# A change to a kernel

A Trainium2 kernel in raw Bass. Each change is traced through the code before it is run; then its result is given, and at the end why.

## The inputs

From the reference program:

~~~python
kernel_name = 'mk_prb_d2_jaxref_r8_0c3c84'
~~~

The reference program's inputs, by name, type and shape:

~~~text
L0_attn_x: float32 [8, 512, 128]
L0_attn_Q: float32 [64, 128, 16]
L0_attn_K: float32 [64, 128, 16]
L0_attn_V: float32 [64, 128, 16]
L0_attn_W: float32 [128, 64, 16]
L0_ffn_router_weight: float32 [32, 128]
L0_ffn_e_score_bias: float32 [32]
L0_ffn_gate_up_proj: float32 [32, 128, 128]
L0_ffn_down_proj: float32 [32, 128, 64]
L0_ffn_shared_gate_w: float32 [128, 128]
L0_ffn_shared_up_w: float32 [128, 128]
L0_ffn_shared_down_w: float32 [128, 128]
L1_attn_norm_w: float32 [128]
L1_attn_Wq: float32 [128, 128]
L1_attn_Wk: float32 [128, 64]
L1_attn_Wv: float32 [128, 64]
L1_attn_Wo: float32 [128, 128]
L1_attn_gate: float32 []
L1_attn_log_temperature: float32 []
L1_ffn_qweights: int32 [6, 128, 128]
L1_ffn_scales: float32 [6, 128, 8]
L1_ffn_biases: float32 [6, 128]
L1_ffn_lora_a: float32 [6, 32, 128]
L1_ffn_lora_b: float32 [6, 128, 32]
L1_ffn_ln_gamma: float32 [3, 128]
L1_ffn_ln_beta: float32 [3, 128]
~~~

## The kernel

This version passes the check below. Parts that the changes do not touch are left out, as marked.

~~~python
from contextlib import ExitStack
import concourse.bass as bass
from concourse import mybir
F32 = mybir.dt.float32
F32R = mybir.dt.float32r
BF16 = mybir.dt.bfloat16
I32 = mybir.dt.int32
U32 = mybir.dt.uint32
ACT = mybir.ActivationFunctionType
ALU = mybir.AluOpType
AX = mybir.AxisListType.X
P = 128
B, T, D = 8, 512, 128
TILES = T // P
H0, DQ = 16, 64
PAIRS = H0 // 2
E, I, TOPK = 32, 64, 6
UNITS = 1 + E // 2
H1, KV1, HD1 = 4, 2, 32
QKV1 = (H1 + 2 * KV1) * HD1
R, GROUP, NLIN = 32, 16, 6
BLOCKS = NLIN // 2
EPS = 1e-5
EPS_RMS = 1e-6
EPS_L2 = 1e-12
NORM_MIN = 1e-12
NEG = -1e30
GONE = -3e38
TAKEN = 3e38
SCALE0 = (DQ / D) / DQ
OUT0 = 1.0 / H0
G = 4
ROUNDS0 = B * PAIRS
TT = B * TILES
LNS = 1 + BLOCKS
STEPS = BLOCKS * G
CHUNKS = [[(0, 3, 0)], [(1, 3, 0)], [(0, 2, 0), (0, 0, 384)], [(1, 2, 0), (1, 0, 384)], [(0, 1, 0)], [(1, 1, 0)]]
NCH = len(CHUNKS)
SLOT = {3: 0, 2: 1, 0: 2, 1: 3}
PROB = {3: 0, 2: 512, 0: 896, 1: 1024}
HALF = 1280
def split_matmul(nc, out, lhs, rhs, start, stop, **kw):
    (lh, ll), (rh, rl) = lhs, rhs
    nc.tensor.matmul(out, lh, rh, start=start, stop=False, **kw)
    nc.tensor.matmul(out, lh, rl, start=False, stop=False, **kw)
    return nc.tensor.matmul(out, ll, rh, start=False, stop=stop, **kw)
class Chain:
    def __init__(self, eng, sem, base):
        self.eng, self.sem, self.base, self.n = eng, sem, base, 0
    def step(self, ins):
        ins.then_inc(self.sem, 1)
        self.n += 1
        self.eng.wait_ge(self.sem, self.base + self.n)
        return self
def build(nc, a, out_dram):
    with ExitStack() as ctx:
        def sb(name, shape, dt=F32):
            return ctx.enter_context(nc.sbuf_tensor(name, shape, dt))
        def sem(name):
            return ctx.enter_context(nc.semaphore(name))
        x_all = sb("x_all", [P, B, TILES, D])
        wraw = sb("wraw", [P, UNITS, 2 * P])
        wqkv_raw = wraw[:, 0:12, :].rearrange("p u n -> p (u n)")
        wqkv_hi = sb("wqkv_hi", [P, 3, PAIRS, P], F32R)
        wqkv_lo = sb("wqkv_lo", [P, 3, PAIRS, P], F32R)
        gu_hi = sb("gu_hi", [P, UNITS, 2 * P], F32R)
        gu_lo = sb("gu_lo", [P, UNITS, 2 * P], F32R)
# ... lines 68 to 70 left out
        ebias = sb("ebias", [P, E])
# ... lines 72 to 76 left out
        lin = sb("lin", [P, NLIN, D])
# ... lines 78 to 93 left out
        xn = sb("xn", [P, TILES, D])
        xt_hi = sb("xt_hi", [P, T], F32R)
        xt_lo = sb("xt_lo", [P, T], F32R)
        wst_hi = sb("wst_hi", [P, 2, P], F32R)
        wst_lo = sb("wst_lo", [P, 2, P], F32R)
        wv_hi = sb("wv_hi", [P, P], F32R)
        wv_lo = sb("wv_lo", [P, P], F32R)
        qk_hi = sb("qk_hi", [P, 2, T], F32R)
        qk_lo = sb("qk_lo", [P, 2, T], F32R)
        v0 = sb("v0", [P, TILES, P])
# ... lines 104 to 109 left out
        comb3 = sb("comb3", [P, TT, P], BF16)
# ... lines 111 to 113 left out
        rsmall = sb("rsmall", [P, 2, TT])
        top8 = sb("top8", [P, TT, 8])
# ... lines 116 to 118 left out
        flat_pt = pt[:, :, :, :, :].rearrange("p h j t q -> p (h j t q)")
        flat_yt = yt[:, :, :].rearrange("p n t -> p (n t)")
        qw = probs[:, 0:NLIN * D].rearrange("p (n d) -> p n d", n=NLIN).bitcast(I32)
        qs = probs[:, HALF:HALF + NLIN * D].rearrange("p (n d) -> p n d", n=NLIN)
        logits, rl, rexp, comb = (flat_yt[:, n * TT * E:(n + 1) * TT * E].rearrange("p (t e) -> p t e", e=E) for n in range(4))
        logits_b = logits.rearrange("p (b t) e -> p b t e", t=TILES)
        xn_setup = [flat_pt[:, s * T:(s + 1) * T].rearrange("p (t d) -> p t d", t=TILES) for s in range(2)]
        xt_setup = [flat_pt[:, (2 + s) * T:(3 + s) * T] for s in range(2)]
        corr = flat_pt[:, 4 * T:4 * T + TT * (E + 2)].rearrange("p (t e) -> p t e", e=E + 2)
        left = flat_pt[:, 0:TT * (E + 2)].rearrange("p (t e) -> p t e", e=E + 2)
        sg = probs[:, 0:2 * T].rearrange("p (s t) -> p s t", s=2)
        hm = probs[:, 2 * T:4 * T].rearrange("p (s t) -> p s t", s=2)
        room = [gu_hi[:, :, :].bitcast(F32).rearrange("p u n -> p (u n)"), gu_lo[:, :, :].bitcast(F32).rearrange("p u n -> p (u n)"),
                flat_yt, wraw[:, :, :].rearrange("p u n -> p (u n)")]
        def rows(v):
            return v.rearrange("p (t n) -> p t n", t=TILES)
# ... lines 135 to 141 left out
        QK = (H1 + KV1) * HD1
# ... lines 143 to 145 left out
        psum = ctx.enter_context(nc.psum_tensor("psum", [P, 8, 512], F32))
        bank = [psum[:, i, :] for i in range(8)]
        score_bank = bank[0:3]
        turn_bank = bank[3:5]
        Q0, Q1, Y = bank[5], bank[6], bank[7]
        ACC = Y
        UNIT_BANKS = [bank[0:3], [bank[3], bank[4], bank[6]]]
        x_loaded = sem("x_loaded")
        qkvw_loaded = sem("qkvw_loaded")
        guw_loaded = sem("guw_loaded")
        w_loaded = sem("w_loaded")
        const_ready = sem("const_ready")
        pool_setup = sem("pool_setup")
        hi_setup = sem("hi_setup")
        lo_setup = sem("lo_setup")
        xt_copied = sem("xt_copied")
        dve_setup = sem("dve_setup")
        act_setup = sem("act_setup")
        lora_done = sem("lora_done")
        dve_chain = sem("dve_chain")
        var_ready = sem("var_ready")
        rstd_ready = sem("rstd_ready")
        row_ready = sem("row_ready")
# ... lines 169 to 172 left out
        rl_ready = sem("rl_ready")
        rexp_done = sem("rexp_done")
        comb_ready = sem("comb_ready")
        combt_done = sem("combt_done")
        combt_ready = sem("combt_ready")
        wst_ready = sem("wst_ready")
        wv_ready = sem("wv_ready")
        qk_done = sem("qk_done")
        qk_hi_ready = sem("qk_hi_ready")
        qk_lo_ready = sem("qk_lo_ready")
        v_done = sem("v_done")
        v_ready = sem("v_ready")
        scored = sem("scored")
        max_ready = sem("max_ready")
        exp_done = sem("exp_done")
# ... lines 188 to 223 left out
        def wait_alone(eng, s, value):
            eng.wait_ge(s, value)
            eng.sem_inc(waits_over, 1)
        x_v = a["x"].rearrange("b (t p) d -> b p t d", p=P)
        out_v = out_dram.rearrange("b (t p) d -> b p t d", p=P)
        GROUPS = B // G
        X_LOADS = 16 * (B + 1)
# ... lines 231 to 254 left out
        W_LOADS = 16 * len(small_loads)
        @block.gpsimd
        def _(pool):
# ... lines 258 to 285 left out
            def stage_qk(n, p):
                pool.tensor_copy(wst_hi[:, :, :], wqkv_hi[:, 0:2, p, :]).then_inc(wst_ready, 1)
                pool.tensor_copy(wst_lo[:, :, :], wqkv_lo[:, 0:2, p, :]).then_inc(wst_ready, 1)
# ... lines 289 to 296 left out
            def stage_gu(n, u, s):
                pool.tensor_copy(gst_hi[:, s, :], gu_hi[:, u, :]).then_inc(gst_ready, 1)
                pool.tensor_copy(gst_lo[:, s, :], gu_lo[:, u, :]).then_inc(gst_ready, 1)
            def stage_first(b):
                stage_qk(b * PAIRS, 0)
                wait_alone(pool, qk_done, (b * PAIRS + 1) * 2)
                stage_qk(b * PAIRS + 1, 1)
            def first_layer(b):
                with pool.Fori(0, PAIRS - 2) as p:
                    divide_by_sums(b * PAIRS + p)
                    wait_alone(pool, qk_done, (b * PAIRS + p) * 2 + 4)
                    stage_qk(b * PAIRS + p + 2, p + 2)
                for s in range(2):
                    divide_by_sums(b * PAIRS + PAIRS - 2 + s)
                    stage_gu(b * UNITS + s, s, s)
                wait_alone(pool, gu_done, b * UNITS + 1)
                stage_gu(b * UNITS + 2, 2, 0)
                with pool.Fori(0, (UNITS - 3) // 2) as i:
                    for s in range(2):
                        wait_alone(pool, gu_done, b * UNITS + i * 2 + s + 2)
                        stage_gu(b * UNITS + i * 2 + s + 3, i * 2 + (s + 3), (s + 1) % 2)
            pool.wait_ge(lo_setup, 2)
            pool.wait_ge(hi_setup, 2)
            stage_first(0)
            with pool.Fori(0, B - 1) as b:
                first_layer(b)
                stage_first(b + 1)
# ... lines 324 to 326 left out
                def inv_sqrt(n, g):
                    pool.wait_ge(var_ready, q * LNS * G + n + 2)
                    s = slice(g * TILES, (g + 1) * TILES)
                    pool.tensor_tensor(rstd[:, s], var[:, s], mhalf[:, s], ALU.pow).then_inc(rstd_ready, 1)
# ... lines 331 to 348 left out
        def _(act):
# ... lines 350 to 353 left out
            with act.Fori(0, B // 2) as i:
                for s in range(2):
                    act.wait_ge(tr_done, i * 2 + s + 1)
                    act.activation(xt_setup[s], bank[s], ACT.Copy).then_inc(xt_copied, 1)
            act.wait_ge(guw_loaded, 16)
            act.activation(gu_hi[:, :, :], wraw[:, :, :], ACT.Copy).then_inc(hi_setup, 1)
            act.wait_ge(rl_ready, 1)
            act.activation(rexp, rl, ACT.Exp).then_inc(rexp_done, 1)
            act.wait_ge(w_loaded, W_LOADS)
            act.activation(w_out0[:, :, :], w_out0[:, :, :], ACT.Copy, scale=OUT0).then_inc(act_setup, 1)
            act.activation(wqkv1[:, :], wqkv1[:, :], ACT.Copy, scale=norm_w[:, 0:1]).then_inc(act_setup, 1)
            act.activation(wo1[:, :], wo1[:, :], ACT.Copy, scale=gate1[:, 0:1]).then_inc(act_setup, 1)
            act.activation(temp1[:, 1:2], temp1[:, 0:1], ACT.Exp).then_inc(act_setup, 1)
            def copy_xt(n):
                act.wait_ge(tr_done, n + (B + 1))
                act.activation(xt_hi[:, :], Q0, ACT.Copy).then_inc(xt_hi_ready, 1)
            def stage_v(p):
                act.activation(wv_hi[:, :], wqkv_hi[:, 2, p, :], ACT.Copy).then_inc(wv_ready, 1)
                act.activation(wv_lo[:, :], wqkv_lo[:, 2, p, :], ACT.Copy).then_inc(wv_ready, 1)
            def exps(rnd, middle=None):
                for c in range(NCH):
                    act.wait_ge(max_ready, rnd * NCH + c + 1)
                    for h, t, o in CHUNKS[c]:
                        w = P * (t + 1)
                        s = slice(SLOT[t], SLOT[t] + 1)
                        last = act.activation(probs[:, h * HALF + PROB[t]:h * HALF + PROB[t] + w], score_bank[c % 3][:, o:o + w],
                                              ACT.Exp, bias=mneg[:, h, s], accum_out=rsum[:, h, s])
                    last.then_inc(exp_done, 1)
                    if c == 2 and middle is not None:
                        middle()
            def values(n, p):
                copy_v(n)
                stage_v(p)
            def copy_v(n):
                act.wait_ge(v_done, n + 1)
                act.activation(v0[:, :, :].rearrange("p t n -> p (t n)"), Q0, ACT.Copy).then_inc(v_ready, 1)
            def split_qk(n, scale):
                act.wait_ge(qk_done, n * 2 + 1)
                act.activation(qk_hi[:, 0, :], Q0, ACT.Copy, scale=scale).then_inc(qk_hi_ready, 1)
                act.wait_ge(qk_done, n * 2 + 2)
                act.activation(qk_hi[:, 1, :], Q1, ACT.Copy).then_inc(qk_hi_ready, 1)
            def copy_y(n, dst):
                act.wait_ge(y_done, n + 1)
                act.activation(dst, Y, ACT.Copy).then_inc(y_ready, 1)
            def silu(n, s, wait_buffer):
                act.wait_ge(gu_done, n + 1)
                if wait_buffer:
                    act.wait_ge(hm_ready, n - 1)
                act.activation(sg[:, s, :], UNIT_BANKS[s][0], ACT.Silu).then_inc(silu_done, 1)
            def store_rows(n, src):
                act.activation(x_all[:, n, :, :].rearrange("p t d -> p (t d)"), src, ACT.Copy).then_inc(rows_ready, 1)
            def first_pair(b):
                copy_xt(b)
                split_qk(b * PAIRS, SCALE0)
                act.wait_ge(combt_done, b + 1)
                act.activation(combt[:, :], bank[4].bitcast(BF16)[:, 0:T], ACT.Copy).then_inc(combt_ready, 1)
                stage_v(0)
                exps(b * PAIRS)
                split_qk(b * PAIRS + 1, SCALE0)
            def first_layer(b):
                with act.Fori(0, PAIRS - 2) as p:
                    pair = b * PAIRS + p
                    exps(pair + 1, lambda: values(pair, p + 1))
                    split_qk(pair + 2, SCALE0)
                    copy_y(pair, yt[:, p, :])
                pair = b * PAIRS + PAIRS - 1
                exps(pair, lambda: values(pair - 1, PAIRS - 1))
                copy_y(pair - 1, yt[:, PAIRS - 2, :])
                copy_v(pair)
                act.wait_ge(turned, pair * NCH + NCH)
                silu(b * UNITS, 0, False)
                copy_y(pair, yt[:, PAIRS - 1, :])
                silu(b * UNITS + 1, 1, False)
                silu(b * UNITS + 2, 0, True)
                with act.Fori(0, (UNITS - 3) // 2) as i:
                    for s in range(2):
                        silu(b * UNITS + i * 2 + (s + 3), (s + 1) % 2, True)
            def take_rows(b):
                act.wait_ge(acc_done, b + 1)
                store_rows(b, ACC)
            first_pair(0)
            with act.Fori(0, B - 1) as b:
                first_layer(b)
                first_pair(b + 1)
                take_rows(b)
            first_layer(B - 1)
            take_rows(B - 1)
# ... lines 441 to 455 left out
                def take_ffn(g):
                    act.wait_ge(ffn_done, n0 + g + 1)
                    act.activation(xn1[g].rearrange("p t d -> p (t d)"), bank[g], ACT.Copy).then_inc(ffn_ready, 1)
# ... lines 459 to 464 left out
                def take_rows1(g):
                    act.wait_ge(rows_done, n0 + g + 1)
                    store_rows(n0 + g, Q0)
# ... lines 468 to 476 left out
        GROUP_LINKS = (2 * LNS + 4) * G
        @block.vector
        def _(dve):
# ... lines 480 to 488 left out
            def norm_rows(b, dst):
                for t in range(TILES):
                    last = dve.tensor_scalar(dst[:, t, :], x_all[:, b, t, :], mv_b[:, b, t, 0:1], rstd_b[:, b, t:t + 1],
                                             ALU.subtract, ALU.mult)
                last.then_inc(row_ready, 1)
            def take_logits(b, s):
                dve.wait_ge(logits_done, b + 1)
                dve.tensor_copy(logits_b[:, b, :, :], bank[2 + s][:, 0:TILES * E].rearrange("p (t e) -> p t e", e=E)).then_inc(dve_chain, 1)
            for s in range(2):
                dve.wait_ge(rstd_ready, s + 1)
                norm_rows(s, xn_setup[s])
            dve.wait_ge(hi_setup, 1)
            dve.tensor_tensor(wqkv_lo[:, :, :, :].rearrange("p a b n -> p (a b n)"), wqkv_raw,
                              wqkv_hi[:, :, :, :].rearrange("p a b n -> p (a b n)").bitcast(F32), ALU.subtract).then_inc(lo_setup, 1)
            dve.wait_ge(rstd_ready, B)
            with dve.Fori(0, B // 2 - 1) as i:
                for s in range(2):
                    take_logits(i * 2 + s, s)
                    norm_rows(i * 2 + (s + 2), xn_setup[s])
            for s in range(2):
                take_logits(B - 2 + s, s)
            chain.n += B
            dve.wait_ge(dve_chain, chain.n)
            def over_experts(v):
                return v.unsqueeze(2).to_broadcast([P, TT, E])
            sm, ri = rsmall[:, 0, :], rsmall[:, 1, :]
            chain.step(dve.tensor_reduce(sm, logits, AX, ALU.max, negate=True))
            dve.tensor_tensor(rl, logits, over_experts(sm), ALU.add).then_inc(rl_ready, 1)
            dve.wait_ge(hi_setup, 2)
            dve.tensor_tensor(gu_lo[:, :, :], wraw[:, :, :], gu_hi[:, :, :].bitcast(F32), ALU.subtract).then_inc(lo_setup, 1)
            dve.wait_ge(w_loaded, W_LOADS)
            dve.wait_ge(rexp_done, 1)
            chain.step(dve.tensor_reduce(sm, rexp, AX, ALU.add))
            chain.step(dve.reciprocal(ri, sm))
            chain.step(dve.tensor_tensor(rl, rexp, over_experts(ri), ALU.mult))
            chain.step(dve.tensor_tensor(corr[:, :, 0:E], rl, ebias[:, :].unsqueeze(1).to_broadcast([P, TT, E]), ALU.add))
            for t in range(TT):
                last = dve.max(top8[:, t, :], corr[:, t, 0:E])
            chain.step(last)
            chain.step(dve.memset(top8[:, :, TOPK:8], GONE))
            dve.wait_ge(const_ready, 1)
            for t in range(TT):
                last = dve.match_replace(left[:, t, :], top8[:, t, :], corr[:, t, :], TAKEN)
            chain.step(last)
            chain.step(dve.tensor_tensor(comb, left[:, :, 0:E], corr[:, :, 0:E], ALU.not_equal))
            chain.step(dve.tensor_tensor(comb, comb, rl, ALU.mult))
            chain.step(dve.tensor_reduce(sm, comb, AX, ALU.add))
            chain.step(dve.tensor_scalar(sm, sm, NORM_MIN, None, ALU.max))
            chain.step(dve.reciprocal(ri, sm))
            chain.step(dve.tensor_tensor(comb, comb, over_experts(ri), ALU.mult))
            chain.step(dve.tensor_copy(comb3[:, :, 0:E], comb))
            chain.step(dve.tensor_tensor(comb, comb, comb3[:, :, 0:E], ALU.subtract))
            chain.step(dve.tensor_copy(comb3[:, :, E:2 * E], comb))
            dve.tensor_tensor(comb3[:, :, 2 * E:3 * E], comb, comb3[:, :, E:2 * E], ALU.subtract).then_inc(comb_ready, 1)
            dve.tensor_copy(lin[:, :, :], qw).then_inc(dve_setup, 1)
            dve.wait_ge(dve_setup, 1)
            dve.tensor_scalar(lin[:, :, :], lin[:, :, :], 1.0 / 7.5, -1.0, ALU.mult, ALU.add).then_inc(dve_setup, 1)
            dve.wait_ge(dve_setup, 2)
            dve.tensor_tensor(lin[:, :, :], lin[:, :, :], qs, ALU.mult).then_inc(dve_setup, 1)
            dve.wait_ge(dve_setup, 3)
            dve.wait_ge(lora_done, 1)
            lin_v = lin[:, :, :].rearrange("p i o -> p (i o)")
            dve.tensor_tensor(lin_v[:, 0:512], lin_v[:, 0:512], bank[4], ALU.add).then_inc(dve_setup, 1)
            dve.tensor_tensor(lin_v[:, 512:768], lin_v[:, 512:768], bank[5][:, 0:256], ALU.add).then_inc(dve_setup, 1)
            def split_xt(b):
                dve.wait_ge(xt_hi_ready, b + 1)
                dve.tensor_tensor(xt_lo[:, :], Q0, xt_hi[:, :].bitcast(F32), ALU.subtract).then_inc(xt_lo_ready, 1)
            def split_qk(n, scale):
                dve.wait_ge(qk_hi_ready, n * 2 + 1)
                dve.scalar_tensor_tensor(qk_lo[:, 0, :], Q0, scale, qk_hi[:, 0, :].bitcast(F32),
                                         ALU.mult, ALU.subtract).then_inc(qk_lo_ready, 1)
                dve.wait_ge(qk_hi_ready, n * 2 + 2)
                dve.tensor_tensor(qk_lo[:, 1, :], Q1, qk_hi[:, 1, :].bitcast(F32), ALU.subtract).then_inc(qk_lo_ready, 1)
# ... lines 562 to 566 left out
            def row_maxima(rnd, c):
                dve.wait_ge(scored, rnd * NCH + c + 1)
                for h, t, o in CHUNKS[c]:
                    last = dve.tensor_reduce(mneg[:, h, SLOT[t]:SLOT[t] + 1], score_bank[c % 3][:, o:o + P * (t + 1)], AX, ALU.max, negate=True)
                last.then_inc(max_ready, 1)
            def invert_sums(rnd, c):
                dve.wait_ge(exp_done, rnd * NCH + c + 1)
                h, s = CHUNKS[c][0][0], SLOT[CHUNKS[c][0][1]]
                s = slice(s, s + len(CHUNKS[c]))
                dve.reciprocal(rinv[:, h, s], rsum[:, h, s]).then_inc(rinv_ready, 1)
            LAG = 2
            def attend(turn, score):
                for c in range(NCH):
                    if turn is not None:
                        take_turned(turn, c)
                    if score is not None:
                        row_maxima(score, c)
                        if c >= LAG:
                            invert_sums(score, c - LAG)
                if score is not None:
                    for c in range(NCH - LAG, NCH):
                        invert_sums(score, c)
            def hidden(n, s, wait_buffer):
                dve.wait_ge(silu_done, n + 1)
                dve.tensor_tensor(sg[:, s, :], sg[:, s, :], UNIT_BANKS[s][1], ALU.mult).then_inc(su_done, 1)
                dve.wait_ge(su_done, n + 1)
                if wait_buffer is not None:
                    dve.wait_ge(down_done, wait_buffer)
                dve.tensor_tensor(hm[:, s, :], sg[:, s, :], UNIT_BANKS[s][2], ALU.mult).then_inc(hm_ready, 1)
            def first_pair(b):
                split_xt(b)
                split_qk(b * PAIRS, SCALE0)
                attend(None, b * PAIRS)
                split_qk(b * PAIRS + 1, SCALE0)
            def first_layer(b, last=False):
                with dve.Fori(0, PAIRS - 2) as p:
                    pair = b * PAIRS + p
                    attend(pair, pair + 1)
                    split_qk(pair + 2, SCALE0)
                pair = b * PAIRS + PAIRS - 1
                attend(pair - 1, pair)
                attend(pair, None)
                for u in range(3):
                    hidden(b * UNITS + u, u % 2, b * UNITS + 1 if u == 2 else None)
                if not last:
                    wait_alone(dve, tr_done, b + (B + 1))
                    norm_rows(b + 1, xn)
                with dve.Fori(0, (UNITS - 3) // 2) as i:
                    for s in range(2):
                        hidden(b * UNITS + i * 2 + (s + 3), (s + 1) % 2, b * UNITS + i * 2 + (s + 2))
            norm_rows(0, xn)
            first_pair(0)
            with dve.Fori(0, B - 1) as b:
                first_layer(b)
                first_pair(b + 1)
# ... lines 622 to 663 left out
                def add_hidden(i):
                    k, g = i // G, i % G
                    dve.wait_ge(f_done, n0 * (BLOCKS - 1) + i + 1)
                    dve.scalar_tensor_tensor(ht[g], bank[g], bias_col[:, 2 * k + 1:2 * k + 2], ht[g], ALU.add, ALU.add).then_inc(h_ready, 1)
# ... lines 668 to 698 left out
        def _(pe):
            mm = nc.tensor.matmul
            K = dict(skip_group_check=True)
            def transpose_rows(dst, src):
                for t in range(TILES):
                    last = nc.tensor.transpose(dst[:, t * P:(t + 1) * P], src[:, t, :], ident[:, :])
                return last
            pe.wait_ge(const_ready, 1)
            def turn_rows(b, s):
                pe.wait_ge(row_ready, b + 1)
                transpose_rows(bank[s], xn_setup[s]).then_inc(tr_done, 1)
            def router_logits(b, s):
                pe.wait_ge(xt_copied, b + 1)
                for t in range(TILES):
                    last = mm(bank[2 + s][:, t * E:(t + 1) * E], xt_setup[s][:, t * P:(t + 1) * P], rw_raw[:, :], start=True, stop=True)
                last.then_inc(logits_done, 1)
# ... lines 715 to 721 left out
            router_logits(B - 1, 1)
            pe.wait_ge(w_loaded, W_LOADS)
            for i in range(NLIN):
                o = psum[:, 4:6, :].rearrange("p b n -> p (b n)")[:, i * D:(i + 1) * D]
                last = mm(o, la[:, i, :], lb[:, i, :], start=True, stop=True)
            last.then_inc(lora_done, 1)
            pe.wait_ge(act_setup, 4)
            pe.wait_ge(comb_ready, 1)
            pe.wait_ge(dve_setup, 5)
            pe.wait_ge(lo_setup, 2)
            def project_qk(n):
                pe.wait_ge(wst_ready, n * 2 + 2)
                for i, rb in enumerate((Q0, Q1)):
                    split_matmul(nc, rb, (wst_hi[:, i, :], wst_lo[:, i, :]), (xt_hi[:, :], xt_lo[:, :]), True, True).then_inc(qk_done, 1)
            def project_v(n):
                pe.wait_ge(wv_ready, n * 2 + 2)
                for t in range(TILES):
                    c = slice(t * P, (t + 1) * P)
                    last = split_matmul(nc, Q0[:, c], (xt_hi[:, c], xt_lo[:, c]), (wv_hi[:, :], wv_lo[:, :]), True, True)
                last.then_inc(v_done, 1)
            def score_chunk(rnd, c, head_rows, first_round):
                if c >= 3 or not first_round:
                    pe.wait_ge(exp_done, rnd * NCH + (c - 2))
                sc = score_bank[c % 3]
                for i, (h, t, o) in enumerate(CHUNKS[c]):
                    r = head_rows[h]
                    w = P * (t + 1)
                    qs_, ks = slice(t * P, (t + 1) * P), slice(0, w)
                    split_matmul(nc, sc[:, o:o + w], (qk_hi[r, 0, qs_], qk_lo[r, 0, qs_]), (qk_hi[r, 1, ks], qk_lo[r, 1, ks]), i == 0, False, **K)
                    last = mm(sc[:, o + w - P:o + w], identb[:, :], causal[:, :], start=False, stop=True, **K)
                last.then_inc(scored, 1)
            def turn_chunk(rnd, c):
                pe.wait_ge(normed, rnd * NCH + c + 1)
                if c >= 2:
                    pe.wait_ge(pt_ready, rnd * NCH + (c - 1))
                for h, t, o in CHUNKS[c]:
                    for j in range(t + 1):
                        s = h * HALF + PROB[t] + j * P
                        last = nc.tensor.transpose(turn_bank[c % 2][:, o + j * P:o + (j + 1) * P], probs[:, s:s + P], ident[:, :])
                last.then_inc(turned, 1)
            def attend(turn, score, head_rows, qk, first_round=False, middle=None, ahead=None):
                for c in range(NCH):
                    if turn is not None and not (c == 0 and ahead is not None):
                        turn_chunk(turn, c)
                    if score is not None:
                        if c == 0:
                            pe.wait_ge(qk_lo_ready, qk * 2 + 2)
                        score_chunk(score, c, head_rows, first_round)
                    if c == 0 and ahead is not None:
                        ahead()
                        turn_chunk(turn, c)
                    if c == 2 and middle is not None:
                        middle()
# ... lines 775 to 783 left out
            def weigh_pair(n):
                pe.wait_ge(v_ready, n + 1)
                weigh_values(n, lambda k, h: v0[:, k, h * DQ:(h + 1) * DQ], DQ, 0)
# ... lines 787 to 794 left out
            def unit_down(u, n, s):
                pe.wait_ge(hm_ready, n + 1)
                for t in range(TILES):
                    last = mm(ACC[:, t * P:(t + 1) * P], hm[:, s, t * P:(t + 1) * P], down[:, u, :], start=False, stop=False, **K)
                return last.then_inc(down_done, 1)
            def project_out(t):
                for p in range(PAIRS):
                    last = mm(ACC[:, t * P:(t + 1) * P], yt[:, p, t * P:(t + 1) * P], w_out0[:, p, :], start=False, stop=False, **K)
                return last
            def first_rows(b):
                pe.wait_ge(row_ready, b + (B + 1))
                transpose_rows(Q0, xn).then_inc(tr_done, 1)
            def first_projection(b):
                for t in range(TILES):
                    last = nc.tensor.transpose(bank[4].bitcast(BF16)[:, t * P:(t + 1) * P], comb3_b[:, b, t, :], identb[:, :])
                last.then_inc(combt_done, 1)
                pe.wait_ge(xt_lo_ready, b + 1)
                project_qk(b * PAIRS)
            def first_scores(b, chunks):
                for c in chunks:
                    if c == 0:
                        pe.wait_ge(qk_lo_ready, b * PAIRS * 2 + 2)
                    score_chunk(b * PAIRS, c, ROWS0, True)
            def first_layer(b):
                with pe.Fori(0, PAIRS - 2) as p:
                    pair = b * PAIRS + p
                    attend(pair, pair + 1, ROWS0, pair + 1, middle=lambda: project_v(pair))
                    wait_alone(pe, v_ready, pair + 1)
                    project_qk(pair + 2)
                    weigh_pair(pair)
                pair = b * PAIRS + PAIRS - 1
                attend(pair - 1, pair, ROWS0, pair, middle=lambda: project_v(pair - 1))
                weigh_pair(pair - 1)
                project_v(pair)
                for c in range(3):
                    turn_chunk(pair, c)
                wait_alone(pe, exp_done, pair * NCH + NCH)
                wait_alone(pe, combt_ready, b + 1)
                project_unit(0, b * UNITS, 0, False)
                for c in range(3, NCH):
                    turn_chunk(pair, c)
                weigh_pair(pair)
                project_unit(1, b * UNITS + 1, 1, False)
                pe.wait_ge(y_ready, pair + 1)
                mm(ACC, ident[:, :], x_all[:, b, :, :].rearrange("p t d -> p (t d)"), start=True, stop=False, **K)
                unit_down(0, b * UNITS, 0)
                project_unit(2, b * UNITS + 2, 0, True)
                unit_down(1, b * UNITS + 1, 1)
                with pe.Fori(0, (UNITS - 3) // 2) as i:
                    for s in range(2):
                        n = b * UNITS + i * 2 + (s + 3)
                        project_unit(i * 2 + (s + 3), n, (s + 1) % 2, True)
                        unit_down(i * 2 + (s + 2), n - 1, s % 2)
            def last_unit(b):
                unit_down(UNITS - 1, b * UNITS + UNITS - 1, (UNITS - 1) % 2)
            first_rows(0)
            first_projection(0)
            first_scores(0, range(NCH))
            project_qk(1)
            with pe.Fori(0, B - 1) as b:
                first_layer(b)
                first_rows(b + 1)
                project_out(0)
                last_unit(b)
                first_projection(b + 1)
                project_out(1)
                first_scores(b + 1, range(3))
                project_out(2)
                first_scores(b + 1, range(3, NCH))
                project_qk((b + 1) * PAIRS + 1)
                project_out(3).then_inc(acc_done, 1)
            first_layer(B - 1)
            last_unit(B - 1)
            for t in range(TILES):
                last = project_out(t)
            last.then_inc(acc_done, 1)
            with pe.Fori(0, GROUPS) as q:
                n0 = q * G
                for g in range(G):
                    pe.wait_ge(row_ready, n0 + 2 * B + g + 1)
# ... lines 875 to 949 left out
def kernel(**inputs):
# ... lines 951 to 955 left out
    def heads_first(w):
        return w.transpose(1, 2, 0).reshape(D, H0 * DQ)
# ... lines 958 to 986 left out
    for name, v in lay.items():
        v = _np.ascontiguousarray(v)
        arrays[f"in_{name}"] = v
        args[name] = nc.dram_tensor(f"in_{name}", v.shape, _mybir.dt.from_np(v.dtype), kind="ExternalInput").ap()
    out = nc.dram_tensor("out_rows", (B, T, D), F32, kind="ExternalOutput").ap()
# ... lines 992 to 995 left out
~~~

## The check

Each version is built for the chip and then run in the instruction-level simulator with its race detector on. The run must end, and the outputs must be finite and agree with the reference within bounds. A version can fail by a data race, a semaphore race, a deadlock, NaN or inf, wrong values, a read of memory that it has not written, or a refusal by the build. The simulator fills memory that was never written with NaN and refuses most reads of bytes that still belong to an earlier tile.

## Change 1, to the kernel above

~~~diff
--- before.py
+++ after.py
@@ -36,6 +36,8 @@
 STEPS = BLOCKS * G
 CHUNKS = [[(0, 3, 0)], [(1, 3, 0)], [(0, 2, 0), (0, 0, 384)], [(1, 2, 0), (1, 0, 384)], [(0, 1, 0)], [(1, 1, 0)]]
 NCH = len(CHUNKS)
+VHALVES = H0 * DQ // 512
+FILLS = TILES * VHALVES
 SLOT = {3: 0, 2: 1, 0: 2, 1: 3}
 PROB = {3: 0, 2: 512, 0: 896, 1: 1024}
 HALF = 1280
@@ -96,8 +98,6 @@
         xt_lo = sb("xt_lo", [P, T], F32R)
         wst_hi = sb("wst_hi", [P, 2, P], F32R)
         wst_lo = sb("wst_lo", [P, 2, P], F32R)
-        wv_hi = sb("wv_hi", [P, P], F32R)
-        wv_lo = sb("wv_lo", [P, P], F32R)
         qk_hi = sb("qk_hi", [P, 2, T], F32R)
         qk_lo = sb("qk_lo", [P, 2, T], F32R)
         v0 = sb("v0", [P, TILES, P])
@@ -126,6 +126,9 @@
         xt_setup = [flat_pt[:, (2 + s) * T:(3 + s) * T] for s in range(2)]
         corr = flat_pt[:, 4 * T:4 * T + TT * (E + 2)].rearrange("p (t e) -> p t e", e=E + 2)
         left = flat_pt[:, 0:TT * (E + 2)].rearrange("p (t e) -> p t e", e=E + 2)
+        lora = flat_pt[:, 4 * T + TT * (E + 2):4 * T + TT * (E + 2) + NLIN * D]
+        v_all = wraw[:, :, :].rearrange("p u n -> p (u n)")[:, 0:TILES * H0 * DQ].rearrange("p (t n) -> p t n", t=TILES)
+        v_pairs = v_all.rearrange("p t (n m) -> p t n m", m=P)
         sg = probs[:, 0:2 * T].rearrange("p (s t) -> p s t", s=2)
         hm = probs[:, 2 * T:4 * T].rearrange("p (s t) -> p s t", s=2)
         room = [gu_hi[:, :, :].bitcast(F32).rearrange("p u n -> p (u n)"), gu_lo[:, :, :].bitcast(F32).rearrange("p u n -> p (u n)"),
@@ -159,9 +162,10 @@
         hi_setup = sem("hi_setup")
         lo_setup = sem("lo_setup")
         xt_copied = sem("xt_copied")
-        dve_setup = sem("dve_setup")
         act_setup = sem("act_setup")
         lora_done = sem("lora_done")
+        lora_taken = sem("lora_taken")
+        lin_ready = sem("lin_ready")
         dve_chain = sem("dve_chain")
         var_ready = sem("var_ready")
         rstd_ready = sem("rstd_ready")
@@ -176,11 +180,11 @@
         combt_done = sem("combt_done")
         combt_ready = sem("combt_ready")
         wst_ready = sem("wst_ready")
-        wv_ready = sem("wv_ready")
         qk_done = sem("qk_done")
         qk_hi_ready = sem("qk_hi_ready")
         qk_lo_ready = sem("qk_lo_ready")
         v_done = sem("v_done")
+        v_taken = sem("v_taken")
         v_ready = sem("v_ready")
         scored = sem("scored")
         max_ready = sem("max_ready")
@@ -315,9 +319,20 @@
                     for s in range(2):
                         wait_alone(pool, gu_done, b * UNITS + i * 2 + s + 2)
                         stage_gu(b * UNITS + i * 2 + s + 3, i * 2 + (s + 3), (s + 1) % 2)
+            pool.wait_ge(lo_setup, 1)
+            stage_qk(0, 0)
+            pool.wait_ge(hi_setup, 2)
+            pool.tensor_tensor(gu_lo[:, :, :], wraw[:, :, :], gu_hi[:, :, :].bitcast(F32), ALU.subtract).then_inc(lo_setup, 1)
+            pool.wait_ge(w_loaded, W_LOADS)
+            setup.step(pool.tensor_copy(lin[:, :, :], qw))
+            setup.step(pool.tensor_scalar(lin[:, :, :], lin[:, :, :], 1.0 / 7.5, -1.0, ALU.mult, ALU.add))
+            setup.step(pool.tensor_tensor(lin[:, :, :], lin[:, :, :], qs, ALU.mult))
+            pool.wait_ge(lora_taken, 2)
+            pool.tensor_tensor(lin[:, :, :].rearrange("p i o -> p (i o)"), lin[:, :, :].rearrange("p i o -> p (i o)"), lora,
+                               ALU.add).then_inc(lin_ready, 1)
+            pool.wait_ge(qk_done, 2)
+            stage_qk(1, 1)
             pool.wait_ge(lo_setup, 2)
-            pool.wait_ge(hi_setup, 2)
-            stage_first(0)
             with pool.Fori(0, B - 1) as b:
                 first_layer(b)
                 stage_first(b + 1)
@@ -355,21 +370,19 @@
                 for s in range(2):
                     act.wait_ge(tr_done, i * 2 + s + 1)
                     act.activation(xt_setup[s], bank[s], ACT.Copy).then_inc(xt_copied, 1)
-            act.wait_ge(guw_loaded, 16)
-            act.activation(gu_hi[:, :, :], wraw[:, :, :], ACT.Copy).then_inc(hi_setup, 1)
-            act.wait_ge(rl_ready, 1)
-            act.activation(rexp, rl, ACT.Exp).then_inc(rexp_done, 1)
             act.wait_ge(w_loaded, W_LOADS)
             act.activation(w_out0[:, :, :], w_out0[:, :, :], ACT.Copy, scale=OUT0).then_inc(act_setup, 1)
             act.activation(wqkv1[:, :], wqkv1[:, :], ACT.Copy, scale=norm_w[:, 0:1]).then_inc(act_setup, 1)
             act.activation(wo1[:, :], wo1[:, :], ACT.Copy, scale=gate1[:, 0:1]).then_inc(act_setup, 1)
             act.activation(temp1[:, 1:2], temp1[:, 0:1], ACT.Exp).then_inc(act_setup, 1)
+            act.wait_ge(lora_done, 1)
+            act.activation(lora[:, 0:512], bank[6], ACT.Copy).then_inc(lora_taken, 1)
+            act.activation(lora[:, 512:NLIN * D], bank[7][:, 0:NLIN * D - 512], ACT.Copy).then_inc(lora_taken, 1)
+            act.wait_ge(guw_loaded, 16)
+            act.activation(gu_hi[:, :, :], wraw[:, :, :], ACT.Copy).then_inc(hi_setup, 1)
             def copy_xt(n):
                 act.wait_ge(tr_done, n + (B + 1))
                 act.activation(xt_hi[:, :], Q0, ACT.Copy).then_inc(xt_hi_ready, 1)
-            def stage_v(p):
-                act.activation(wv_hi[:, :], wqkv_hi[:, 2, p, :], ACT.Copy).then_inc(wv_ready, 1)
-                act.activation(wv_lo[:, :], wqkv_lo[:, 2, p, :], ACT.Copy).then_inc(wv_ready, 1)
             def exps(rnd, middle=None):
                 for c in range(NCH):
                     act.wait_ge(max_ready, rnd * NCH + c + 1)
@@ -381,12 +394,13 @@
                     last.then_inc(exp_done, 1)
                     if c == 2 and middle is not None:
                         middle()
-            def values(n, p):
-                copy_v(n)
-                stage_v(p)
-            def copy_v(n):
-                act.wait_ge(v_done, n + 1)
-                act.activation(v0[:, :, :].rearrange("p t n -> p (t n)"), Q0, ACT.Copy).then_inc(v_ready, 1)
+            def take_values(b):
+                for f in range(FILLS):
+                    t, half = f // VHALVES, f % VHALVES
+                    act.wait_ge(v_done, b * FILLS + f + 1)
+                    act.activation(v_all[:, t, half * 512:(half + 1) * 512], bank[3 + f % 2], ACT.Copy).then_inc(v_taken, 1)
+            def stage_v(n, p):
+                act.activation(v0[:, :, :], v_pairs[:, :, p, :], ACT.Copy).then_inc(v_ready, 1)
             def split_qk(n, scale):
                 act.wait_ge(qk_done, n * 2 + 1)
                 act.activation(qk_hi[:, 0, :], Q0, ACT.Copy, scale=scale).then_inc(qk_hi_ready, 1)
@@ -402,24 +416,25 @@
                 act.activation(sg[:, s, :], UNIT_BANKS[s][0], ACT.Silu).then_inc(silu_done, 1)
             def store_rows(n, src):
                 act.activation(x_all[:, n, :, :].rearrange("p t d -> p (t d)"), src, ACT.Copy).then_inc(rows_ready, 1)
-            def first_pair(b):
-                copy_xt(b)
-                split_qk(b * PAIRS, SCALE0)
+            def copy_combt(b):
                 act.wait_ge(combt_done, b + 1)
                 act.activation(combt[:, :], bank[4].bitcast(BF16)[:, 0:T], ACT.Copy).then_inc(combt_ready, 1)
-                stage_v(0)
+            def first_pair(b):
+                take_values(b)
+                stage_v(b * PAIRS, 0)
                 exps(b * PAIRS)
                 split_qk(b * PAIRS + 1, SCALE0)
             def first_layer(b):
                 with act.Fori(0, PAIRS - 2) as p:
                     pair = b * PAIRS + p
-                    exps(pair + 1, lambda: values(pair, p + 1))
+                    exps(pair + 1)
                     split_qk(pair + 2, SCALE0)
                     copy_y(pair, yt[:, p, :])
+                    stage_v(pair + 1, p + 1)
                 pair = b * PAIRS + PAIRS - 1
-                exps(pair, lambda: values(pair - 1, PAIRS - 1))
+                exps(pair)
                 copy_y(pair - 1, yt[:, PAIRS - 2, :])
-                copy_v(pair)
+                stage_v(pair, PAIRS - 1)
                 act.wait_ge(turned, pair * NCH + NCH)
                 silu(b * UNITS, 0, False)
                 copy_y(pair, yt[:, PAIRS - 1, :])
@@ -431,9 +446,18 @@
             def take_rows(b):
                 act.wait_ge(acc_done, b + 1)
                 store_rows(b, ACC)
+            copy_xt(0)
+            act.wait_ge(rl_ready, 1)
+            act.activation(rexp, rl, ACT.Exp).then_inc(rexp_done, 1)
+            split_qk(0, SCALE0)
+            act.wait_ge(lo_setup, 2)
             first_pair(0)
+            copy_combt(0)
             with act.Fori(0, B - 1) as b:
                 first_layer(b)
+                copy_xt(b + 1)
+                split_qk((b + 1) * PAIRS, SCALE0)
+                copy_combt(b + 1)
                 first_pair(b + 1)
                 take_rows(b)
             first_layer(B - 1)
@@ -494,62 +518,6 @@
             def take_logits(b, s):
                 dve.wait_ge(logits_done, b + 1)
                 dve.tensor_copy(logits_b[:, b, :, :], bank[2 + s][:, 0:TILES * E].rearrange("p (t e) -> p t e", e=E)).then_inc(dve_chain, 1)
-            for s in range(2):
-                dve.wait_ge(rstd_ready, s + 1)
-                norm_rows(s, xn_setup[s])
-            dve.wait_ge(hi_setup, 1)
-            dve.tensor_tensor(wqkv_lo[:, :, :, :].rearrange("p a b n -> p (a b n)"), wqkv_raw,
-                              wqkv_hi[:, :, :, :].rearrange("p a b n -> p (a b n)").bitcast(F32), ALU.subtract).then_inc(lo_setup, 1)
-            dve.wait_ge(rstd_ready, B)
-            with dve.Fori(0, B // 2 - 1) as i:
-                for s in range(2):
-                    take_logits(i * 2 + s, s)
-                    norm_rows(i * 2 + (s + 2), xn_setup[s])
-            for s in range(2):
-                take_logits(B - 2 + s, s)
-            chain.n += B
-            dve.wait_ge(dve_chain, chain.n)
-            def over_experts(v):
-                return v.unsqueeze(2).to_broadcast([P, TT, E])
-            sm, ri = rsmall[:, 0, :], rsmall[:, 1, :]
-            chain.step(dve.tensor_reduce(sm, logits, AX, ALU.max, negate=True))
-            dve.tensor_tensor(rl, logits, over_experts(sm), ALU.add).then_inc(rl_ready, 1)
-            dve.wait_ge(hi_setup, 2)
-            dve.tensor_tensor(gu_lo[:, :, :], wraw[:, :, :], gu_hi[:, :, :].bitcast(F32), ALU.subtract).then_inc(lo_setup, 1)
-            dve.wait_ge(w_loaded, W_LOADS)
-            dve.wait_ge(rexp_done, 1)
-            chain.step(dve.tensor_reduce(sm, rexp, AX, ALU.add))
-            chain.step(dve.reciprocal(ri, sm))
-            chain.step(dve.tensor_tensor(rl, rexp, over_experts(ri), ALU.mult))
-            chain.step(dve.tensor_tensor(corr[:, :, 0:E], rl, ebias[:, :].unsqueeze(1).to_broadcast([P, TT, E]), ALU.add))
-            for t in range(TT):
-                last = dve.max(top8[:, t, :], corr[:, t, 0:E])
-            chain.step(last)
-            chain.step(dve.memset(top8[:, :, TOPK:8], GONE))
-            dve.wait_ge(const_ready, 1)
-            for t in range(TT):
-                last = dve.match_replace(left[:, t, :], top8[:, t, :], corr[:, t, :], TAKEN)
-            chain.step(last)
-            chain.step(dve.tensor_tensor(comb, left[:, :, 0:E], corr[:, :, 0:E], ALU.not_equal))
-            chain.step(dve.tensor_tensor(comb, comb, rl, ALU.mult))
-            chain.step(dve.tensor_reduce(sm, comb, AX, ALU.add))
-            chain.step(dve.tensor_scalar(sm, sm, NORM_MIN, None, ALU.max))
-            chain.step(dve.reciprocal(ri, sm))
-            chain.step(dve.tensor_tensor(comb, comb, over_experts(ri), ALU.mult))
-            chain.step(dve.tensor_copy(comb3[:, :, 0:E], comb))
-            chain.step(dve.tensor_tensor(comb, comb, comb3[:, :, 0:E], ALU.subtract))
-            chain.step(dve.tensor_copy(comb3[:, :, E:2 * E], comb))
-            dve.tensor_tensor(comb3[:, :, 2 * E:3 * E], comb, comb3[:, :, E:2 * E], ALU.subtract).then_inc(comb_ready, 1)
-            dve.tensor_copy(lin[:, :, :], qw).then_inc(dve_setup, 1)
-            dve.wait_ge(dve_setup, 1)
-            dve.tensor_scalar(lin[:, :, :], lin[:, :, :], 1.0 / 7.5, -1.0, ALU.mult, ALU.add).then_inc(dve_setup, 1)
-            dve.wait_ge(dve_setup, 2)
-            dve.tensor_tensor(lin[:, :, :], lin[:, :, :], qs, ALU.mult).then_inc(dve_setup, 1)
-            dve.wait_ge(dve_setup, 3)
-            dve.wait_ge(lora_done, 1)
-            lin_v = lin[:, :, :].rearrange("p i o -> p (i o)")
-            dve.tensor_tensor(lin_v[:, 0:512], lin_v[:, 0:512], bank[4], ALU.add).then_inc(dve_setup, 1)
-            dve.tensor_tensor(lin_v[:, 512:768], lin_v[:, 512:768], bank[5][:, 0:256], ALU.add).then_inc(dve_setup, 1)
             def split_xt(b):
                 dve.wait_ge(xt_hi_ready, b + 1)
                 dve.tensor_tensor(xt_lo[:, :], Q0, xt_hi[:, :].bitcast(F32), ALU.subtract).then_inc(xt_lo_ready, 1)
@@ -574,6 +542,61 @@
                 h, s = CHUNKS[c][0][0], SLOT[CHUNKS[c][0][1]]
                 s = slice(s, s + len(CHUNKS[c]))
                 dve.reciprocal(rinv[:, h, s], rsum[:, h, s]).then_inc(rinv_ready, 1)
+            for s in range(2):
+                dve.wait_ge(rstd_ready, s + 1)
+                norm_rows(s, xn_setup[s])
+            dve.wait_ge(hi_setup, 1)
+            dve.tensor_tensor(wqkv_lo[:, :, :, :].rearrange("p a b n -> p (a b n)"), wqkv_raw,
+                              wqkv_hi[:, :, :, :].rearrange("p a b n -> p (a b n)").bitcast(F32), ALU.subtract).then_inc(lo_setup, 1)
+            dve.wait_ge(rstd_ready, B)
+            with dve.Fori(0, B // 2 - 1) as i:
+                for s in range(2):
+                    take_logits(i * 2 + s, s)
+                    norm_rows(i * 2 + (s + 2), xn_setup[s])
+            for s in range(2):
+                take_logits(B - 2 + s, s)
+            chain.n += B
+            dve.wait_ge(dve_chain, chain.n)
+            norm_rows(0, xn)
+            def over_experts(v):
+                return v.unsqueeze(2).to_broadcast([P, TT, E])
+            sm, ri = rsmall[:, 0, :], rsmall[:, 1, :]
+            chain.step(dve.tensor_reduce(sm, logits, AX, ALU.max, negate=True))
+            dve.tensor_tensor(rl, logits, over_experts(sm), ALU.add).then_inc(rl_ready, 1)
+            split_xt(0)
+            dve.wait_ge(rexp_done, 1)
+            chain.step(dve.tensor_reduce(sm, rexp, AX, ALU.add))
+            chain.step(dve.reciprocal(ri, sm))
+            split_qk(0, SCALE0)
+            chain.step(dve.tensor_tensor(rl, rexp, over_experts(ri), ALU.mult))
+            dve.wait_ge(w_loaded, W_LOADS)
+            chain.step(dve.tensor_tensor(corr[:, :, 0:E], rl, ebias[:, :].unsqueeze(1).to_broadcast([P, TT, E]), ALU.add))
+            for t in range(TT):
+                last = dve.max(top8[:, t, :], corr[:, t, 0:E])
+            chain.step(last)
+            for c in range(3):
+                row_maxima(0, c)
+            chain.step(dve.memset(top8[:, :, TOPK:8], GONE))
+            dve.wait_ge(const_ready, 1)
+            for t in range(TT):
+                last = dve.match_replace(left[:, t, :], top8[:, t, :], corr[:, t, :], TAKEN)
+            chain.step(last)
+            for c in range(3):
+                row_maxima(0, c + 3)
+                invert_sums(0, c)
+            chain.step(dve.tensor_tensor(comb, left[:, :, 0:E], corr[:, :, 0:E], ALU.not_equal))
+            chain.step(dve.tensor_tensor(comb, comb, rl, ALU.mult))
+            chain.step(dve.tensor_reduce(sm, comb, AX, ALU.add))
+            chain.step(dve.tensor_scalar(sm, sm, NORM_MIN, None, ALU.max))
+            chain.step(dve.reciprocal(ri, sm))
+            chain.step(dve.tensor_tensor(comb, comb, over_experts(ri), ALU.mult))
+            for c in range(3, NCH):
+                invert_sums(0, c)
+            split_qk(1, SCALE0)
+            chain.step(dve.tensor_copy(comb3[:, :, 0:E], comb))
+            chain.step(dve.tensor_tensor(comb, comb, comb3[:, :, 0:E], ALU.subtract))
+            chain.step(dve.tensor_copy(comb3[:, :, E:2 * E], comb))
+            dve.tensor_tensor(comb3[:, :, 2 * E:3 * E], comb, comb3[:, :, E:2 * E], ALU.subtract).then_inc(comb_ready, 1)
             LAG = 2
             def attend(turn, score):
                 for c in range(NCH):
@@ -614,8 +637,6 @@
                 with dve.Fori(0, (UNITS - 3) // 2) as i:
                     for s in range(2):
                         hidden(b * UNITS + i * 2 + (s + 3), (s + 1) % 2, b * UNITS + i * 2 + (s + 2))
-            norm_rows(0, xn)
-            first_pair(0)
             with dve.Fori(0, B - 1) as b:
                 first_layer(b)
                 first_pair(b + 1)
@@ -722,23 +743,24 @@
             router_logits(B - 1, 1)
             pe.wait_ge(w_loaded, W_LOADS)
             for i in range(NLIN):
-                o = psum[:, 4:6, :].rearrange("p b n -> p (b n)")[:, i * D:(i + 1) * D]
+                o = psum[:, 6:8, :].rearrange("p b n -> p (b n)")[:, i * D:(i + 1) * D]
                 last = mm(o, la[:, i, :], lb[:, i, :], start=True, stop=True)
             last.then_inc(lora_done, 1)
-            pe.wait_ge(act_setup, 4)
-            pe.wait_ge(comb_ready, 1)
-            pe.wait_ge(dve_setup, 5)
-            pe.wait_ge(lo_setup, 2)
+            pe.wait_ge(lora_taken, 2)
             def project_qk(n):
                 pe.wait_ge(wst_ready, n * 2 + 2)
                 for i, rb in enumerate((Q0, Q1)):
                     split_matmul(nc, rb, (wst_hi[:, i, :], wst_lo[:, i, :]), (xt_hi[:, :], xt_lo[:, :]), True, True).then_inc(qk_done, 1)
-            def project_v(n):
-                pe.wait_ge(wv_ready, n * 2 + 2)
-                for t in range(TILES):
-                    c = slice(t * P, (t + 1) * P)
-                    last = split_matmul(nc, Q0[:, c], (xt_hi[:, c], xt_lo[:, c]), (wv_hi[:, :], wv_lo[:, :]), True, True)
-                last.then_inc(v_done, 1)
+            def project_values(b):
+                for f in range(FILLS):
+                    t, half = f // VHALVES, f % VHALVES
+                    if f >= 2:
+                        pe.wait_ge(v_taken, b * FILLS + f - 1)
+                    elif f == 1 and not isinstance(b, int):
+                        pe.wait_ge(combt_ready, b + 1)
+                    c, n = slice(t * P, (t + 1) * P), PAIRS // VHALVES
+                    w = [v[:, 2, half * n:(half + 1) * n, :].rearrange("p n m -> p (n m)") for v in (wqkv_hi, wqkv_lo)]
+                    split_matmul(nc, bank[3 + f % 2], (xt_hi[:, c], xt_lo[:, c]), w, True, True).then_inc(v_done, 1)
             def score_chunk(rnd, c, head_rows, first_round):
                 if c >= 3 or not first_round:
                     pe.wait_ge(exp_done, rnd * NCH + (c - 2))
@@ -804,12 +826,14 @@
             def first_rows(b):
                 pe.wait_ge(row_ready, b + (B + 1))
                 transpose_rows(Q0, xn).then_inc(tr_done, 1)
-            def first_projection(b):
+            def turn_weights(b):
                 for t in range(TILES):
                     last = nc.tensor.transpose(bank[4].bitcast(BF16)[:, t * P:(t + 1) * P], comb3_b[:, b, t, :], identb[:, :])
                 last.then_inc(combt_done, 1)
+            def first_projections(b):
                 pe.wait_ge(xt_lo_ready, b + 1)
                 project_qk(b * PAIRS)
+                project_values(b)
             def first_scores(b, chunks):
                 for c in chunks:
                     if c == 0:
@@ -818,14 +842,12 @@
             def first_layer(b):
                 with pe.Fori(0, PAIRS - 2) as p:
                     pair = b * PAIRS + p
-                    attend(pair, pair + 1, ROWS0, pair + 1, middle=lambda: project_v(pair))
-                    wait_alone(pe, v_ready, pair + 1)
+                    attend(pair, pair + 1, ROWS0, pair + 1)
                     project_qk(pair + 2)
                     weigh_pair(pair)
                 pair = b * PAIRS + PAIRS - 1
-                attend(pair - 1, pair, ROWS0, pair, middle=lambda: project_v(pair - 1))
+                attend(pair - 1, pair, ROWS0, pair)
                 weigh_pair(pair - 1)
-                project_v(pair)
                 for c in range(3):
                     turn_chunk(pair, c)
                 wait_alone(pe, exp_done, pair * NCH + NCH)
@@ -847,27 +869,34 @@
                         unit_down(i * 2 + (s + 2), n - 1, s % 2)
             def last_unit(b):
                 unit_down(UNITS - 1, b * UNITS + UNITS - 1, (UNITS - 1) % 2)
+            pe.wait_ge(lo_setup, 1)
             first_rows(0)
-            first_projection(0)
+            first_projections(0)
             first_scores(0, range(NCH))
             project_qk(1)
+            pe.wait_ge(comb_ready, 1)
+            pe.wait_ge(v_taken, FILLS)
+            turn_weights(0)
+            pe.wait_ge(act_setup, 4)
             with pe.Fori(0, B - 1) as b:
                 first_layer(b)
                 first_rows(b + 1)
                 project_out(0)
                 last_unit(b)
-                first_projection(b + 1)
+                turn_weights(b + 1)
+                first_projections(b + 1)
+                first_scores(b + 1, range(3))
                 project_out(1)
-                first_scores(b + 1, range(3))
-                project_out(2)
                 first_scores(b + 1, range(3, NCH))
                 project_qk((b + 1) * PAIRS + 1)
+                project_out(2)
                 project_out(3).then_inc(acc_done, 1)
             first_layer(B - 1)
             last_unit(B - 1)
             for t in range(TILES):
                 last = project_out(t)
             last.then_inc(acc_done, 1)
+            pe.wait_ge(lin_ready, 1)
             with pe.Fori(0, GROUPS) as q:
                 n0 = q * G
                 for g in range(G):
~~~

### Trace

1. The hunks in order:
   - New constants: VHALVES = 16·64/512 = 2, FILLS = 8.
   - wv_hi and wv_lo are dropped. New views are `lora` on flat_pt, and `v_all` and `v_pairs` on wraw.
   - dve_setup and wv_ready go; lora_taken, lin_ready and v_taken come.
   - Pool now does stage_qk(0,0), gu_lo, the whole of lin, and stage_qk(1,1).
   - ACT moves gu_hi and rexp, copies banks 6 and 7 into `lora`, and gets take_values (banks 3 and 4 into v_all) and stage_v (v_all into v0).
   - DVE interleaves round 0 of the scores with the router chain and loses gu_lo and lin.
   - PE puts LoRA in banks 6 and 7 and projects all values at once (project_values). turn_weights is split off and several waits move.

2. Space. wraw has 17·256 = 4352 columns and v_all needs 4·1024 = 4096, so it fits. `lora` starts at 2048 + 32·34 = 3136 and ends at 3904. flat_pt is h j t q; its declaration is left out, but 2·4·4·128 = 4096 columns would hold it. corr ends at 3136, so `lora` does not overlap it.

3. Does v_all overwrite wraw while it is still needed? ACT reads wraw for gu_hi earlier on its own queue. Pool reads it for gu_lo and increments lo_setup to 2. ACT has `act.wait_ge(lo_setup, 2)` before first_pair(0). DVE's read for wqkv_lo gave lo_setup 1. That line orders all three, so the overlap is closed.

4. lo_setup now has two incrementers. DVE's comes first, and Pool waits `lo_setup, 1` before its own. The value 2 therefore means both, and 1 can only be DVE's. No semaphore race here.

5. Is there a deadlock in round 0?
   - PE waits lora_taken 2. ACT gives it after w_loaded and lora_done, both earlier on PE or on the DMA side.
   - PE then waits lo_setup 1 and row_ready B+1. DVE gives the latter with `norm_rows(0, xn)`.
   - tr_done 9 lets ACT do copy_xt(0). DVE writes rl before split_xt(0), so ACT's rexp comes next.
   - PE's project_qk(0) needs wst_ready 2, given by Pool's stage_qk(0,0) after lo_setup 1.
   - project_values at f=2 waits v_taken 1. ACT reaches take_values once lo_setup is 2, which needs only hi_setup 2 from ACT itself.
   - DVE's row_maxima(0,0..2) waits scored 1..3. Chunk 3 waits exp_done 1, and ACT gives it after max_ready 1. split_qk(1) needs wst_ready 4, which Pool reaches after lora_taken 2 and qk_done 2.
   
   No cycle appears.

6. The lin work moves from DVE to Pool. Its sources are `qw = probs[:, 0:768]` and `qs = probs[:, 1280:2048]`. Who next writes probs? ACT's exps(0) does. Chunk 0 is (h 0, t 3): it writes `probs[:, 0:512]`. Chunk 1 is (1,3) and writes probs[1280:1792]. Before the change PE waited `dve_setup, 5` ahead of first_rows(0), and DVE finished lin before split_xt, so exps(0) was behind both reads. Those waits are removed. What orders Pool's reads now?

7. Pool's order is:
   - stage_qk(0,0) (wst_ready 2)
   - gu_lo (lo_setup 2)
   - wait w_loaded
   - `setup.step(pool.tensor_copy(lin[:, :, :], qw))`
   - scale
   - multiply by qs
   - lora_taken wait
   - add (lin_ready 1)
   - wait qk_done 2
   - stage_qk(1,1) (wst_ready 4)

   Increments after the qw read are the Chain's own semaphore, lin_ready and wst_ready 3 and 4. lin_ready is waited on by PE only after the whole first layer. wst_ready 4 is waited on in project_qk(1), which follows `first_scores(0, range(NCH))`.

8. ACT's path to exps(0) chunk 0 is lo_setup 2 (given before the qw read), v_done 1..8, its own stage_v, then max_ready 1. max_ready 1 comes from row_maxima(0,0), which follows scored 1, qk_lo_ready 2, qk_done 2 and wst_ready 2. Each lies at or before gu_lo on Pool's side. No printed edge leads from Pool's copy of qw, or its multiply by qs, to ACT's Exp into the same bytes. Pool's Chain semaphore is named in left-out lines, but no wait on it is printed on this path, and the diff adds none. Could Pool always win in time? The three lin passes run over 768 columns against several matmuls. The Trainium skill says engines run in parallel and meet only through semaphores, so timing does not order them. The accesses to probs[0:512] and probs[1280:1792] are unordered: a data race.

9. Second place: `take_values(b)` ends with an activation into v_all, and `stage_v(b * PAIRS, 0)` is the next ACT instruction, reading v_pairs of those bytes. No act.wait_ge on v_taken stands between; only PE waits on v_taken. The Trainium skill has ScalarE's queue as strict FIFO, which is issue order. Its page on VectorE measures that a reader straight behind its writer can see stale data, including a ScalarE accumulator output used as the next scale, and calls for a semaphore. The last fill, t=3 half 1, covers pairs 4..7. Pair 0 is in half 0, whose last fill is f=6, one instruction earlier. So the read after write on v_all has no wait either: a second race on the same engine.

10. Remaining places, briefly:
    - `lora` is read by Pool before its later divide_by_sums. take_turned's pt writes presumably follow normed, though both bodies are left out.
    - v0 is overwritten by stage_v(pair+1) after copy_y(pair), whose y_done wait covers PE's use of v0.
    - Mid-loop project_values writes bank 3 first; unit 15's reads of banks 3, 4 and 6 end before hm_ready, which unit_down waited on. At f=1 bank 4 waits combt_ready b+1.
    - Pool operands (gu_lo, lin, lora) are all SBUF, since ACT evacuates PSUM first.
    - The DVE chain's count of steps is unchanged.

11. Weighing. No build refusal or cycle was found. The probs conflict of step 8 is unordered on every schedule, and the v_all read of step 9 adds a second unordered pair. With the race detector on, a data race is the expected first failure. Wrong values would only be its consequence.

Verdict before the run: it fails with a data race (chance of passing: 5 in 100).

### Result

The version failed with a data race.

~~~text
RaceCondition: Single-core race (core 0)
READ(wraw) without proper synchronization with prior op WRITE(wraw) which is Activation instruction #50, but this READ is only synchronized with Activation instructions through #49.
Prior Instruction I-944 : ACT Activation wait:S[v_done]>=7 out=[dt.float32@wraw_set+3072:[[4352, 128], [1, 512]]] in=[dt.float32@psum_set+1536:[[4096, 128], [1, 512]], 0, 1, 0] func=ActivationFunctionType.Copy  update:S[v_taken]++1
Current Instruction I-947 : ACT Activation out=[dt.float32@v0_set:[[512, 128], [1, 512]]] in=[dt.float32@wraw_set:[[4352, 128], [1024, 4], [1, 128]], 0, 1, 0] func=ActivationFunctionType.Copy  update:S[v_ready]++1
~~~

## Trying a fix

Step 9 found this: I-947 is `stage_v(b * PAIRS, 0)`, I-944 (#50) the fill f=6, unwaited; #49 is f=5, known through `v_done` 8. The patch also orders step 8's `probs` reads and `copy_combt(0)`'s read of bank 4 before `turn_chunk(0, 1)` writes it.

~~~diff
--- before.py
+++ after.py
@@ -422,4 +422,5 @@
             def first_pair(b):
                 take_values(b)
+                act.wait_ge(v_taken, b * FILLS + FILLS)
                 stage_v(b * PAIRS, 0)
                 exps(b * PAIRS)
@@ -452,4 +453,5 @@
             split_qk(0, SCALE0)
             act.wait_ge(lo_setup, 2)
+            act.wait_ge(lin_ready, 1)
             first_pair(0)
             copy_combt(0)
@@ -878,4 +880,5 @@
             pe.wait_ge(v_taken, FILLS)
             turn_weights(0)
+            pe.wait_ge(combt_ready, 1)
             pe.wait_ge(act_setup, 4)
             with pe.Fori(0, B - 1) as b:
~~~

All eight fills increment `v_taken` before the new wait, so its count is met in every batch. `lin_ready` needs only `lora_taken`, `hi_setup` and loads, all earlier than ACT's wait; `combt_ready` 1 needs `combt_done` 1, just issued. No cycle and no extra space follow. The remaining risk lies in an ordering through left-out lines, such as users of `setup`, `flat_pt` or `wraw`, that these faults hid. Chance of passing: 80 in 100.

The patched version passed the check.

The run confirms that the three waits together clear the check and close no cycle; the patched version was not run on a chip. The `v_taken` wait cures the reported fault. The other two were not tested alone. The forecast's "needs only" is false: Pool first waits `lo_setup` 1, which DVE gives. What it says of `combt_ready` 1 is true but incomplete: ACT must also have issued all of `first_pair(0)`, which itself waits on PE, DVE and Pool. The `lin_ready` wait stands ahead of `take_values(0)`, although only `exps(0)` writes `probs`, so it gives up the overlap of all of Pool's work on `lin` with `take_values(0)`.

## Why change 1 failed

A wait proves the fills that it counts and no later one. The fills' own back pressure stops one short of the last fill that overlaps pair 0, and ACT's issue order is not completion; the message itself applies that rule to two instructions of one engine. Before the change ACT did not read back its own copy of the values: it wrote `v0`, and PE, which reads it, waited for `v_ready`.

Whether a chip is harmed is unclear. The Trainium skill measures stale same-engine reads, but its ScalarE case is an accumulator output. It also says one intervening VectorE op removed the hazard, and here another fill intervenes on ScalarE.

The trace in hindsight. Step 9 decided it: it names the fill and the missing `v_taken` wait. Step 11 lists the `probs` conflict of step 8 first. On ACT, `stage_v` precedes `exps`, so the reported pair is met earlier.

The `probs` pair is sound on the printed lines, but no run reported it; the patched version orders it.

Step 10 does not mention a further pair, which no run reported either: `copy_combt(0)` reads bank 4 after `exps(0)`, while `turn_chunk(0, 1)` writes `turn_bank[1]`, the same bank. Before the change the copy stood ahead of `exps(b * PAIRS)`, so PE's `exp_done` waits covered it. Step 2's `flat_pt` size and step 10's `take_turned` rested on left-out lines. Step 5 is false where it says that `lo_setup` 2 "needs only hi_setup 2 from ACT itself": DVE's increment must come first, since Pool waits `lo_setup` 1 before it starts. No cycle follows from that.

To carry over. Where a change makes an engine read back through SBUF what its own earlier instructions wrote, find a wait or an explicit drain that covers the last overlapping write. A back-pressure wait through another engine, such as `v_taken` at f−1, may prove all but the last fills.
